# A change to a kernel

A Trainium2 kernel in Tile for eight cores. Each change is traced through the code before it is run; then its result is given, and at the end why.

## The inputs

From the reference program:

~~~python
kernel_name = 'mk_sandwich_d1_jaxref_r8_a65bbf'
~~~

The reference program's inputs, by name, type and shape, before any split over the cores:

~~~text
L0_attn_x: bfloat16 [4, 512, 256]
L0_attn_Wq: bfloat16 [256, 256]
L0_attn_Wk: bfloat16 [256, 256]
L0_attn_Wv: bfloat16 [256, 256]
L0_attn_Wo: bfloat16 [256, 256]
L0_ffn_gate_w: bfloat16 [16, 256]
L0_ffn_expert_gate_up: bfloat16 [16, 352, 256]
L0_ffn_expert_down: bfloat16 [16, 256, 176]
L0_ffn_shared_gate_up: bfloat16 [1408, 256]
L0_ffn_shared_down: bfloat16 [256, 704]
L0_ffn_shared_gate_vec: bfloat16 [1, 256]
~~~

## The kernel

This version passes the check below. Parts that the changes do not touch are left out, as marked.

~~~python
import numpy as np
from concourse import mybir
import concourse.bass as bass
F16 = mybir.dt.float16
BF = mybir.dt.bfloat16
F32 = mybir.dt.float32
I32 = mybir.dt.int32
ACT = mybir.ActivationFunctionType
ALU = mybir.AluOpType
EPS = 1e-5
G8 = [list(range(8))]
NT = 28
def input_shard_spec():
    return {
        "L0_attn_x": (("core_a", "core_b"), None, None),
        "L0_ffn_expert_gate_up": (("core_a", "core_b", "hbm"), None, None),
        "L0_ffn_expert_down": (("core_a", "core_b", "hbm"), None, None),
    }
def _constants():
    ident = np.eye(128, dtype=np.float32)
    perm = np.zeros((128, 256), np.float32)
    for hd in range(8):
        for d in range(16):
            perm[16 * hd + d, 32 * hd + d] = 1.0
            if d % 2 == 0:
                perm[16 * hd + d + 1, 32 * hd + 16 + d] = -1.0
            else:
                perm[16 * hd + d - 1, 32 * hd + 16 + d] = 1.0
    r = np.arange(128)
# ... lines 30 to 41 left out
    for p in range(128):
        d = p % 32
        tab[p] = cos[:, d // 2] if d < 16 else sin[:, (d - 16) // 2]
    by_half = []
    for h in range(2):
# ... lines 47 to 50 left out
class _Plan:
    LAT = 0.17
    FREES = 30.0
    DUR_FREE = {"big": 3, "one": 1, "two": 1}
    def __init__(self):
        self.ops = []
    def add(self, eng, dur, fn, deps=(), alloc=None, free=None, at=0.0, bias=0.0):
        op = {"e": eng, "d": dur, "fn": fn, "deps": [d for d in deps if d is not None], "alloc": alloc, "free": free, "at": at, "b": bias, "i": len(self.ops)}
        self.ops.append(op)
        return op
    def order(self):
        ops = self.ops
        users = [[] for _ in ops]
        for o in ops:
            for d in o["deps"]:
                users[d["i"]].append(o)
        for o in reversed(ops):
            o["rank"] = o["d"] + o["b"] + max([u["rank"] + self.LAT for u in users[o["i"]]], default=0.0)
        busy = {}
        freed = {k: [0.0] * n for k, n in self.DUR_FREE.items()}
        taken = {k: 0 for k in self.DUR_FREE}
        left = list(ops)
        done = []
        while left:
            best = {}
            for o in left:
                if any("t1" not in d for d in o["deps"]):
                    continue
                t = max([o["at"], busy.get(o["e"], 0.0)] + [d["t1"] + (self.LAT if d["e"] != "P" or o["e"] != "P" else 0.0) for d in o["deps"]])
                k = o["alloc"]
                if k:
                    if taken[k] >= len(freed[k]):
                        continue
                    t = max(t, freed[k][taken[k]] + self.LAT)
                best.setdefault(o["e"], []).append((t, o))
            assert best, "no step can start"
            pick = None
            for e, c in best.items():
                t0 = min(t for t, _ in c)
                t, o = max(((t, o) for t, o in c if t <= t0 + 0.05), key=lambda x: (x[1]["rank"] + (self.FREES if x[1]["free"] else 0.0), -x[1]["i"]))
                if pick is None or t < pick[0]:
                    pick = (t, o)
            t, o = pick
            o["t0"], o["t1"] = t, t + o["d"]
            busy[o["e"]] = o["t1"]
            if o["alloc"]:
                taken[o["alloc"]] += 1
            if o["free"]:
                freed[o["free"]].append(o["t1"])
            left.remove(o)
            done.append(o)
        done.sort(key=lambda o: o["t0"])
        return done
def kernel(tc, ins, outs):
    nc = tc.nc
    ET = mybir.EngineType
    with tc.manual_schedule(engines={ET.PE, ET.Activation, ET.DVE}):
        _body(tc, nc, ins, outs)
SUM_LO, SUM_HI = 1e-25, 1e30
NEG = -3.0e38
def _body(tc, nc, ins, outs):
    ET = mybir.EngineType
    c1_np, c2_np, tab_np, hq_np = _constants()
    c1_d = nc.inline_tensor(c1_np, name="c1")
    c2_d = nc.inline_tensor(c2_np, name="c2")
    tab_d = nc.inline_tensor(tab_np, name="rope")
    hq_d = nc.inline_tensor(hq_np, name="rope_half")
    x_d = ins["L0_attn_x"]
    out_d = outs[0]
    with tc.sbuf_pool(name="sb", bufs=1) as sb, tc.sbuf_pool(name="wk", bufs=3) as wk, \
            tc.psum_pool(name="ps", bufs=1) as ps:
        def big(name):
            return ps.tile([128, 2, 512], F32, name=name, tag="big", bufs=3)
        def one(name, tag="one"):
            return ps.tile([128, 512], F32, name=name, tag=tag, bufs=1)
        nc.scalar.preload_act_table_set("natural_log_exp_and_others")
        xt = [sb.tile([128, 2, 256], BF, name="xt%d" % t) for t in range(2)]
        c1 = sb.tile([128, 384], F16, name="c1")
        c2 = sb.tile([128, 216], F16, name="c2")
        tab = sb.tile([128, 512], F16, name="tab")
        wn = {nm: sb.tile([128, 2, 256], BF, name="w" + nm) for nm in ("k", "q", "v", "o")}
        def load_x(t):
            nc.sync.dma_start(out=xt[t][:], in_=x_d[0, 256 * t:256 * t + 256, :].rearrange("(j p) d -> p j d", p=128))
        def load_w(nm, eng):
            eng.dma_start(out=wn[nm][:], in_=ins["L0_attn_W" + nm].rearrange("(b p) i -> p b i", p=128))
# ... lines 136 to 142 left out
        warm = sb.tile([128, 512], BF, name="warm")
        nc.vector.memset(warm[:], 0.0)
        pid = nc.sync.partition_id()
        h = nc.sync.snap(pid % 2)
        hq = sb.tile([128, 320], F16, name="hq")
        nc.sync.dma_start(out=hq[:], in_=hq_d[bass.ds(h, 1)].rearrange("o p c -> (o p) c"))
        dve_h = nc.vector.snap(nc.vector.partition_id() % 2)
        cnt = sb.tile([128, 2], F32, name="cnt")
        onec = sb.tile([128, 1], F32, name="onec")
        flag = sb.tile([1, 1], I32, name="flag")
        an = [sb.tile([128, 16, 32], F16, name="an%d" % t) for t in range(2)]
        aT = [sb.tile([128, 4, 128], F16, name="aT%d" % t) for t in range(2)]
        wop = sb.tile([128, 2, 16, 32], BF, name="wop")
# ... lines 156 to 159 left out
        VA = [sb.tile([128, 2, 16, 32], F16, name="VA%d" % t) for t in range(2)]
        eps = sb.tile([128, 1], F32, name="eps")
        nc.gpsimd.memset(eps[:], EPS)
        nc.gpsimd.dma_start(out=c2[:], in_=c2_d[:, :])
        for t in range(2):
            nc.vector.memset(VA[t][:, :, :, 16:32], 0.0)
            nc.vector.memset(VA[t][:, :, :, 16:17], 1.0)
        gnat = sb.tile([88, 8, 256], BF, name="gnat")
        snat = sb.tile([88, 2, 256], BF, name="snat")
        dnat = sb.tile([128, 2, 2, 176], BF, name="dnat")
        sdnat = sb.tile([128, 2, 96], BF, name="sdnat")
        xq = sb.tile([128, 2, 256], BF, name="xq")
        gw = sb.tile([17, 256], BF, name="gw")
# ... lines 173 to 182 left out
        GS = sb.tile([128, 16, 4, 6], BF, name="GS")
        GA = [sb.tile([128, 16, 4, 11], BF, name="GA%d" % i) for i in range(2)]
        D = [sb.tile([128, 256], BF, name="D%d" % i) for i in range(4)]
        nc.gpsimd.memset(GS[:, 8:16, :, 5], 0.0)
        dre = sb.tile([128, 2, 22, 2, 8], BF, name="dre")
# ... lines 188 to 192 left out
        T = {}
        pl = _Plan()
        add = pl.add
        GB = 25.0
        NSTIR = 0
        U = 1.0 / 2.0
        def pe(cols):
            return cols * U / 1000.0
        def wtile(shape, dt, name, bufs=3):
            return wk.tile(shape, dt, name=name, tag=name, bufs=bufs)
        kept = {}
        def ptile(shape, dt, name):
            if name not in kept:
                kept[name] = sb.tile(shape, dt, name=name)
            return kept[name]
        def rsqrt(var, key, dep):
            def s0():
                T[key, "v"] = ptile([128, 1], F32, "v_" + key)
                nc.vector.tensor_scalar(out=T[key, "v"][:], in0=var(), scalar1=EPS, scalar2=256.0, op0=ALU.add, op1=ALU.mult)
            def s1():
                T[key, 0] = ptile([128, 1], F32, "y0_" + key)
                nc.vector.tensor_scalar(out=T[key, 0][:].bitcast(I32), in0=T[key, "v"][:].bitcast(I32), scalar1=-0.5, scalar2=1597463007.0, op0=ALU.mult, op1=ALU.add)
            def sa(k):
                def f():
                    T[key, "a"] = ptile([128, 1], F32, "a%d_%s" % (k, key))
                    nc.vector.scalar_tensor_tensor(out=T[key, "a"][:], in0=T[key, k][:], scalar=T[key, "v"][:, 0:1], in1=T[key, k][:], op0=ALU.mult, op1=ALU.mult)
                return f
            def sy(k, c):
                def f():
                    T[key, k + 1] = ptile([128, 1], F32, "y%d_%s" % (k + 1, key))
                    nc.vector.scalar_tensor_tensor(out=T[key, k + 1][:], in0=T[key, "a"][:], scalar=c, in1=T[key, k][:], op0=ALU.subtract, op1=ALU.mult)
                return f
            o = add("V", 0.07, s0, [dep])
            o = add("V", 0.07, s1, [o])
            for k, c in ((0, 3.0), (1, 12.0)):
                o = add("V", 0.13, sa(k), [o])
                o = add("V", 0.07, sy(k, c), [o])
            return o
        def ln(src, key, deps):
            def s0():
                T[key, "bs"] = ptile([128, 6], F32, "bs_" + key)
                nc.vector.bn_stats(out=T[key, "bs"][:], in_=src())
            def s1():
                T[key, "mv"] = ptile([128, 2], F32, "mv_" + key)
                nc.vector.bn_aggr(out=T[key, "mv"][:], in_=T[key, "bs"][:])
            o = add("V", 0.335, s0, deps)
            o = add("V", 0.075, s1, [o])
            return rsqrt(lambda: T[key, "mv"][:, 1:2], key, o)
        xn = [sb.tile([128, 2, 256], F16, name="xn%d" % t) for t in range(2)]
        xnT = [sb.tile([128, 2, 256], F16, name="xnT%d" % t) for t in range(2)]
        wT = {nm: [sb.tile([128, 512], BF, name="wT%s%d" % (nm, i)) for i in range(2)] for nm in ("k", "q")}
        wvT = sb.tile([128, 2, 256], BF, name="wvT")
        KT = [[sb.tile([128, 2, 256], F16, name="KT%d%d" % (t, g)) for g in range(2)] for t in range(2)]
        QT = [sb.tile([128, 4, 128], F16, name="QT%d" % t) for t in range(2)]
        mv1 = [sb.tile([128, 2, 2], F32, name="mv1_%d" % t) for t in range(2)]
        QA = [sb.tile([128, 4, 128], F16, name="QA%d" % t) for t in range(2)]
        o_xnT = []
        for t in range(2):
            def stat(j, t=t):
                def f():
                    T["bsx", t, j] = wtile([128, 6], F32, "bs_x", 4)
                    nc.vector.bn_stats(out=T["bsx", t, j][:], in_=xt[t][:, j, :])
                return f
            def aggr(j, t=t):
                return lambda: nc.vector.bn_aggr(out=mv1[t][:, j, :], in_=T["bsx", t, j][:])
            def rs(t=t):
                lv = wtile([128, 2], F32, "lv", 2)
                nc.scalar.activation(out=lv[:], in_=mv1[t][:, :, 1], func=ACT.Ln, bias=eps[:, 0:1])
                T["rs", t] = wtile([128, 2], F32, "rsx", 2)
                nc.scalar.activation(out=T["rs", t][:], in_=lv[:], func=ACT.Exp, scale=-0.5)
            def app(j, t=t):
                return lambda: nc.vector.tensor_scalar(out=xn[t][:, j, :], in0=xt[t][:, j, :], scalar1=mv1[t][:, j, 0:1], scalar2=T["rs", t][:, j:j + 1],
                                                       op0=ALU.subtract, op1=ALU.mult)
            def xtr(t=t):
                T["xp", t] = big("xp")[:, 0, :].bitcast(F16)[:, 0:512].rearrange("p (a b) -> p a b", a=2)
                for jj in range(2):
                    for hh in range(2):
                        nc.tensor.transpose(T["xp", t][:, hh, 128 * jj:128 * jj + 128], xn[t][:, jj, 128 * hh:128 * hh + 128], ident)
            at = (2.4, 3.25)[t]
            st = [add("V", 0.335, stat(j), at=at) for j in range(2)]
            ag = [add("V", 0.075, aggr(j), [st[j]], bias=3.0) for j in range(2)]
            r = add("A", 0.45, rs, ag)
            ap = [add("V", 0.256, app(j), [r]) for j in range(2)]
            xp = add("P", pe(512), xtr, ap, alloc="big")
            o_xnT.append(add("V", 0.331, lambda t=t: nc.vector.tensor_copy(xnT[t][:], T["xp", t]), [xp], free="big"))
        o_wT = {}
        for nm in ("q", "k"):
            def mm(nm=nm):
                T["wp", nm] = big("wp")
                for ih in range(2):
                    for b in range(2):
                        nc.tensor.matmul(T["wp", nm][:, ih, 256 * b:256 * b + 256], lhsT=wn[nm][:, b, 128 * ih:128 * ih + 128], rhs=perm, start=True, stop=True)
            def cp(ih, nm=nm):
                return lambda: nc.scalar.copy(wT[nm][ih][:], T["wp", nm][:, ih, :])
            o = add("P", pe(1024), mm, at=(3.6 if nm == "q" else 4.0), alloc="big")
            c0 = add("A", 0.478, cp(0), [o])
            c1_ = add("A", 0.478, cp(1), [o, c0], free="big")
            o_wT[nm] = [c0, c1_]
        def wvm():
            T["wvp"] = one("wvp", "two")
            wvv = T["wvp"][:].bitcast(F16)
            for b in range(2):
                for ih in range(2):
                    nc.tensor.transpose(wvv[:, 256 * ih + 128 * b:256 * ih + 128 * b + 128], wn["v"][:, b, 128 * ih:128 * ih + 128].bitcast(F16), ident)
        o = add("P", pe(512), wvm, at=6.7, alloc="two", bias=30.0)
        o_wv = add("A", 0.478, lambda: nc.scalar.copy(wvT[:], T["wvp"][:].bitcast(BF)[:, 0:512].rearrange("p (a b) -> p a b", a=2)), [o], free="two")
        o_QT, o_KT, o_VA = [], [[], []], []
        def proj(nm, t):
            def half(hf_):
                def f():
                    if hf_ == 0:
                        T["pr", nm, t] = big(nm + "p")
                    for g in (2 * hf_, 2 * hf_ + 1):
                        for ih in range(2):
                            nc.tensor.matmul(T["pr", nm, t][:, g // 2, 256 * (g % 2):256 * (g % 2) + 256], lhsT=wT[nm][ih][:, 128 * g:128 * g + 128],
                                             rhs=xnT[t][:, ih, :], start=(ih == 0), stop=(ih == 1))
                return f
            a = add("P", pe(1024), half(0), o_wT[nm] + [o_xnT[t]], alloc="big")
            return add("P", pe(1024), half(1), [a])
        for t in range(2):
            def qmul(t=t):
                src = T["pr", "q", t][:].rearrange("p b (a c g) -> p g (b a) c", a=2, g=2)[:, bass.ds(dve_h, 1)].rearrange("p o a c -> p (o a) c")
                nc.vector.tensor_tensor(out=QA[t][:], in0=src, in1=hq[:, 128 * t:128 * t + 128].unsqueeze(1).to_broadcast([128, 4, 128]), op=ALU.mult)
            def qfold(t=t):
                T["qs", t] = one("qs")
                nc.tensor.matmul(T["qs", t][:], lhsT=fold, rhs=QA[t][:].rearrange("p a b -> p (a b)"), start=True, stop=True)
            def kmul(g, t=t):
                return lambda: nc.vector.tensor_tensor(out=KT[t][g][:], in0=T["pr", "k", t][:, g, :].rearrange("p (a c) -> p a c", a=2),
                                                       in1=tab[:, 256 * t:256 * t + 256].unsqueeze(1).to_broadcast([128, 2, 256]), op=ALU.mult)
            def vmm(t=t):
                T["vp", t] = one("vp")
                for j in range(2):
                    for ih in range(2):
                        nc.tensor.matmul(T["vp", t][:, 256 * j:256 * j + 256], lhsT=xnT[t][:, ih, 128 * j:128 * j + 128], rhs=wvT[:, ih, :], start=(ih == 0), stop=(ih == 1))
# ... lines 327 to 335 left out
        def shp():
            T["sp"] = one("sp_", "two")
            sv = T["sp"][:].bitcast(F16).rearrange("p (a b) -> p a b", a=2)
            for hh in range(2):
                for gu in range(2):
                    nc.tensor.transpose(sv[:, 0, 256 * hh + 88 * gu:256 * hh + 88 * gu + 88], snat[:, gu, 128 * hh:128 * hh + 128].bitcast(F16), ident[0:88, 0:88])
                nc.tensor.transpose(sv[0:96, 1, 128 * hh:128 * hh + 128], sdnat[:, hh, :].bitcast(F16), ident)
        def shc(hh):
            def f():
                ssrc = T["sp"][:].bitcast(BF).rearrange("p (a b) -> p a b", a=2)[:, 0, 256 * hh:256 * hh + 176].rearrange("p (g q) -> p g q", g=2)
                nc.vector.tensor_copy(GS[:, :, 2 * hh:2 * hh + 2, 0:5], ssrc[:, :, 0:80].rearrange("p g (m q) -> p q g m", m=5))
                nc.vector.tensor_copy(GS[:, 0:8, 2 * hh:2 * hh + 2, 5], ssrc[:, :, 80:88].rearrange("p g q -> p q g"))
            return f
        def shd():
            nc.vector.tensor_copy(D[3][0:96, :], T["sp"][:].bitcast(BF).rearrange("p (a b) -> p a b", a=2)[0:96, 1, 0:256])
# ... lines 351 to 354 left out
        def gph(hh):
            def f():
                T["gp", hh] = one("gp", "two")
                gv = T["gp", hh][:].bitcast(F16)
                for j in range(8):
                    nc.tensor.transpose(gv[:, 88 * j:88 * j + 88], gnat[:, j, 128 * hh:128 * hh + 128].bitcast(F16), p88)
            return f
        def gcp(grp, hh):
            def f():
                src = T["gp", hh][:].bitcast(BF)[:, 0:704].rearrange("p (j r e c) -> p r e j c", j=8, r=2, e=2)
                dst = GA[grp][:, :, 2 * hh:2 * hh + 2, :].rearrange("p (e j) g t -> p e j (g t)", e=2)
                nc.vector.tensor_copy(dst, src[:, grp])
            return f
# ... lines 368 to 373 left out
        def dcopy():
            for hh in range(2):
                nc.gpsimd.tensor_copy(dre[:, hh], dnat[:, hh].rearrange("p e (t j) -> p t e j", j=8))
        def dtr():
            T["dp"] = one("dp", "two")[:]
            dv = T["dp"].bitcast(F16)
            for gr in range(3):
                n = (128, 128, 96)[gr]
                for hh in range(2):
                    src = dre[:, hh].rearrange("p t e j -> p (t e j)")[:, 128 * gr:128 * gr + n].bitcast(F16)
                    nc.tensor.transpose(dv[0:n, 256 * gr + 128 * hh:256 * gr + 128 * hh + 128], src, ident)
            for hh in range(2):
                nc.tensor.transpose(dv[:, 768 + 32 * hh:768 + 32 * hh + 17], gw[:, 128 * hh:128 * hh + 128].bitcast(F16), ident[0:17, 0:17])
        def dcp(gr):
            n = (128, 128, 96)[gr]
            return lambda: nc.vector.tensor_copy(D[gr][0:n, :], T["dp"].bitcast(BF)[0:n, 256 * gr:256 * gr + 256])
        gwT = sb.tile([128, 2, 17], BF, name="gwT")
        o = add("G", 0.85, dcopy, at=6.4)
        o = add("P", pe(768), dtr, [o], alloc="two", bias=GB)
        def gwc():
            nc.vector.tensor_copy(gwT[:], T["dp"].bitcast(BF)[:, 768:832].rearrange("p (a b) -> p a b", a=2)[:, :, 0:17])
# ... lines 395 to 399 left out
        GSall = sb.tile([128, 8 * 16, 4, 6], BF, name="GSall")
        GAall = [sb.tile([128, 8 * 16, 4, 11], BF, name="GAall%d" % i) for i in range(2)]
        DS = sb.tile([128, 6, 256], BF, name="DS")
        DA = sb.tile([128, 8, 256], BF, name="DA")
        DB = sb.tile([128, 8, 256], BF, name="DB")
        DC = sb.tile([128, 6, 256], BF, name="DC")
        def send_weights():
            gpat = "R p c -> S p R c"
            dpat = "R (t p) f -> S (R p) t f"
            def gop(dst, src):
                return (dst[:].rearrange("p (r q) a t -> p r (q a t)", r=8), src[:].rearrange("p q a t -> p (q a t)"), gpat, dst)
            sends = [gop(GSall, GS), (DS[:], D[3][0:96, :], dpat, DS), gop(GAall[0], GA[0]), (DA[:], D[0][:], dpat, DA),
                     gop(GAall[1], GA[1]), (DB[:], D[1][:], dpat, DB), (DC[:], D[2][0:96, :], dpat, DC)]
            with tc.collective(replica_groups=G8, shared_outs=[s_[3][:] for s_ in sends], sems=7) as cc:
                incs = [cc.remote_dma_broadcast_einops(d, s_, remote_sem=cc.sems[i], repeat=pat, sizes={"p": 16} if pat is dpat else None) for i, (d, s_, pat, _) in enumerate(sends)]
                for i, s_ in enumerate(sends):
                    cc.wait_inc(cc.sems[i], incs[i], acquire=[s_[3][:]])
        nop = lambda: None
        x_GS = add("X", 2.1, nop, [o_GS])
# ... lines 419 to 425 left out
        def w_gu(t, k, hh):
            if t >= 22:
                return GSall[:, :, 2 * hh + k, t - 22]
            return GAall[t // 11][:, :, 2 * hh + k, t % 11]
        def w_d(t):
            if t >= 22:
                return DS[:, t - 22, :]
            return (DA, DB, DC)[t // 8][:, t % 8, :]
        def x_up(t):
            return x_GS if t >= 22 else (x_G0, x_G1)[t // 11]
        def x_down(t):
            return x_DS if t >= 22 else (x_DA, x_DB, x_DC)[t // 8]
        WoT = sb.tile([128, 4, 256], BF, name="WoT")
        def wpad():
            nc.gpsimd.tensor_copy(wop[:, :, :, 0:16], wn["o"][:].rearrange("p b (h d) -> p b h d", d=16))
        def wom():
            T["op"] = one("op_", "two")
            ov = T["op"][:].bitcast(F16)
            for b in range(2):
                for g in range(4):
                    nc.tensor.transpose(ov[:, 256 * g + 128 * b:256 * g + 128 * b + 128], wop[:, b, 4 * g:4 * g + 4, :].rearrange("p h d -> p (h d)").bitcast(F16), ident)
        def woc():
            nc.vector.tensor_copy(WoT[:].rearrange("p a b -> p (a b)"), T["op"][:].bitcast(BF))
        o = add("G", 0.85, wpad, at=7.3)
        o = add("P", 0.5, wom, [o], alloc="two", bias=10.0)
        o_wo = add("V", 0.66, woc, [o], free="two")
        NB = {0: (128, 64), 1: (128, 128, 128, 64)}
        W = {0: 192, 1: 448}
        def att_pair(t, i):
            g, pr = i // 2, i % 2
            def f():
                sx = T["sx", t, i] = big("sx")
                for kb in range(len(NB[t])):
                    n = NB[t][kb]
                    for j in range(2):
                        rows = slice(64 * pr + 32 * j, 64 * pr + 32 * j + 32)
                        nc.tensor.matmul(sx[:, j, 128 * kb:128 * kb + n], lhsT=KT[kb // 2][g // 2][rows, g % 2, 128 * (kb % 2):128 * (kb % 2) + 128], rhs=QT[t][rows, g, 128 - n:128],
                                         start=True, stop=True, tile_position=(64 * pr + 32 * j, 0))
            return f
        def att_exp(t, i):
            def f():
                px = T["px", t, i] = wtile([128, 2, W[t]], BF, "px%d" % t, 8)
                nc.scalar.activation(out=px[:], in_=T["sx", t, i][:, :, 0:W[t]], func=ACT.Exp)
            return f
        def att_mask(t, i):
            def f():
                px = T["px", t, i]
                vx = px[:, :, W[t] - 192:W[t]].rearrange("p i (a c) -> p i a c", c=64)[:, :, 0:3:2, :]
                nc.vector.tensor_tensor(out=vx, in0=vx, in1=mask.unsqueeze(1).unsqueeze(1).to_broadcast([128, 2, 2, 64]), op=ALU.mult)
            return f
        def att_pv(t, g):
            def f():
                if g == 0:
                    T["po", t] = one("po%d" % t)
                po = T["po", t]
                nb = len(NB[t])
                for kb in range(nb):
                    n = NB[t][kb]
                    for j in range(4):
                        hd = 4 * g + j
                        nc.tensor.matmul(po[32 * j:32 * j + 32, 128 * g + 128 - n:128 * g + 128], lhsT=VA[kb // 2][:, kb % 2, hd, :], rhs=T["px", t, hd // 2][:, j % 2, 128 * kb:128 * kb + n],
                                         start=(kb == 0), stop=(kb == nb - 1), skip_group_check=True, tile_position=(0, 32 * j))
            return f
        x1 = [sb.tile([128, 256], F32, name="x1_%d" % t) for t in range(2)]
        x1c = [sb.tile([128, 256], F32, name="x1c_%d" % t) for t in range(2)]
        xn2T = [sb.tile([128, 2, 128], F16, name="xn2T%d" % t) for t in range(2)]
        cwsg = [sb.tile([128, 2, 128], BF, name="cwsg%d" % t) for t in range(2)]
        o_x2, o_cw, o_x1c, o_po, o_exp, o_ok, o_res = [], [], [], [], [], [], {}
        def attention(t, prev):
            pvs = None
            for g in range(4):
                ms = []
                for i in (2 * g, 2 * g + 1):
                    deps = [o_QT[t], o_KT[0][g // 2]] + ([o_KT[1][g // 2]] if t else []) + [prev]
                    prev = add("P", (0.15, 0.35)[t], att_pair(t, i), deps, alloc="big", bias=(4.0, 0.0)[t])
                    e = add("A", (0.371, 0.798)[t], att_exp(t, i), [prev], free="big")
                    o_exp.append(e)
                    ms.append(add("V", 0.2, att_mask(t, i), [e]))
                pvs = add("P", (0.25, 0.5)[t], att_pv(t, g), ms + [o_VA[0]] + ([o_VA[1]] if t else []) + ([pvs] if pvs else []), alloc=(None if pvs else "one"))
            o_po.append(pvs)
            return prev
        def mid(t):
            key = "m%d" % t
            def n_1():
                T[key, "pT"] = wtile([128, 16, 32], F32, "pT", 2)
                nc.vector.transpose(out=T[key, "pT"][:].rearrange("p a b -> p (a b)"), in_=T["po", t][:])
            def n0():
                T[key, "rc"] = wtile([128, 16], F32, "rc", 2)
                nc.vector.reciprocal(out=T[key, "rc"][:], in_=T[key, "pT"][:, :, 16])
            def n1():
                nc.vector.tensor_tensor(out=an[t][:, :, 0:16], in0=T[key, "pT"][:, :, 0:16], in1=T[key, "rc"][:].unsqueeze(2).to_broadcast([128, 16, 16]), op=ALU.mult)
            def n4():
                nc.vector.transpose(out=aT[t][:].rearrange("p a b -> p (a b)"), in_=an[t][:].rearrange("p a b -> p (a b)"))
            def n2():
                T[key, "cl"] = wtile([128, 16], F32, "cl", 2)
                nc.vector.tensor_scalar(out=T[key, "cl"][:], in0=T[key, "pT"][:, :, 16], scalar1=SUM_LO, scalar2=SUM_HI, op0=ALU.max, op1=ALU.min)
            def n3():
                T[key, "eq"] = wtile([128, 16], F32, "eq", 2)
                nc.vector.scalar_tensor_tensor(out=T[key, "eq"][:], in0=T[key, "cl"][:], scalar=1.0, in1=T[key, "pT"][:, :, 16], op0=ALU.mult, op1=ALU.is_equal, accum_out=cnt[:, t:t + 1])
            o = ot = add("V", 0.66, n_1, [o_po[t]], free="one")
            o = add("V", 0.17, n0, [o])
            o = add("V", 0.335, n1, [o])
            o = add("V", 0.6, n4, [o])
            n = add("V", 0.1, n2, [ot])
            o_ok.append(add("V", 0.1, n3, [n]))
            return o
        def wo_ln(t, o):
            key = "m%d" % t
            first = len(pl.ops)
            def tr(src, name):
                def f():
                    T[key, name] = one("tp", "two")[:].bitcast(F16)
                    for kk in range(2):
                        nc.tensor.transpose(T[key, name][:, 128 * kk:128 * kk + 128], T[key, src][:, 128 * kk:128 * kk + 128], ident)
                return f
            def wo():
                T[key, "wo"] = one("wo", "two")
                for kk in range(4):
                    nc.tensor.matmul(T[key, "wo"][:, 0:256], lhsT=aT[t][:, kk, :], rhs=WoT[:, kk, :], start=(kk == 0), stop=(kk == 3))
            o = add("P", 0.85, wo, o + [o_wo], alloc="two", bias=(0.0, 12.0)[t])
            o = ln(lambda: T[key, "wo"][:, 0:256], "a" + key, [o])
            def res():
                nc.vector.scalar_tensor_tensor(out=x1[t][:], in0=T[key, "wo"][:, 0:256], scalar=T["a" + key, 2][:, 0:1], in1=xq[:, t, :], op0=ALU.mult, op1=ALU.add)
            o_res[t] = o = add("V", 0.396, res, [o], free="two")
            o = ln(lambda: x1[t][:], "b" + key, [o])
            def nrm():
                T[key, "xn2"] = ptile([128, 256], F16, "xn2_" + key)
                nc.vector.tensor_scalar(out=T[key, "xn2"][:], in0=x1[t][:], scalar1=T["b" + key, "mv"][:, 0:1], scalar2=T["b" + key, 2][:, 0:1], op0=ALU.subtract, op1=ALU.mult)
            o = add("V", 0.32, nrm, [o])
            o = add("P", pe(256), tr("xn2", "tp2"), [o], alloc="two")
            o = add("V", 0.2, lambda: nc.vector.tensor_copy(xn2T[t][:], T[key, "tp2"][:, 0:256].rearrange("p (a b) -> p a b", a=2)), [o], free="two")
            o_x2.append(o)
            def c0():
                T[key, "mr"] = ptile([128, 1], F32, "mr_" + key)
                nc.vector.tensor_tensor(out=T[key, "mr"][:], in0=T["a" + key, "mv"][:, 0:1], in1=T["a" + key, 2][:], op=ALU.mult)
            def c1f():
                nc.vector.tensor_scalar(out=x1c[t][:], in0=x1[t][:], scalar1=T[key, "mr"][:, 0:1], scalar2=None, op0=ALU.subtract)
            o = add("V", 0.07, c0, [o_res[t]])
            o_x1c.append(add("V", 0.263, c1f, [o]))
            return pl.ops[first:]
        def router(t, o):
            key = "m%d" % t
            def r0():
                T[key, "lg"] = one("lg", "two")
                for kk in range(2):
                    nc.tensor.matmul(T[key, "lg"][:, 0:17], lhsT=xn2T[t][:, kk, :], rhs=gwT[:, kk, :], start=(kk == 0), stop=(kk == 1))
            def r1():
                T[key, "l"] = wtile([128, 17], F32, "l", 2)
                nc.vector.tensor_copy(T[key, "l"][:], T[key, "lg"][:, 0:17])
            def r2():
                T[key, "m8"] = wtile([128, 8], F32, "m8", 2)
                nc.vector.max(out=T[key, "m8"][:], in_=T[key, "l"][:, 0:16])
            def r3():
                ls = T[key, "ls"] = wtile([128, 17], F32, "ls", 2)
                nc.vector.tensor_scalar(out=ls[:, 16:17], in0=T[key, "l"][:, 16:17], scalar1=-1.0, scalar2=None, op0=ALU.mult)
                nc.vector.tensor_scalar(out=ls[:, 0:16], in0=T[key, "l"][:, 0:16], scalar1=T[key, "m8"][:, 0:1], scalar2=None, op0=ALU.subtract)
            def r4():
                T[key, "e"] = wtile([128, 17], F32, "e", 2)
                nc.scalar.activation(out=T[key, "e"][:], in_=T[key, "ls"][:], func=ACT.Tanh, scale=0.5)
            def r5():
                m4 = T[key, "m4"] = wtile([128, 8], F32, "m4", 2)
                nc.vector.tensor_copy(m4[:, 0:4], T[key, "m8"][:, 0:4])
                nc.vector.memset(m4[:, 4:8], 3.0e38)
            def r6():
                T[key, "rl"] = wtile([128, 16], F32, "rl", 2)
                nc.vector.match_replace(out=T[key, "rl"][:], in_to_replace=T[key, "m4"][:], in_values=T[key, "l"][:, 0:16], imm_value=-3.0e38)
            def r7():
                T[key, "sel"] = wtile([128, 16], F32, "sel", 2)
                nc.vector.tensor_tensor(out=T[key, "sel"][:], in0=T[key, "rl"][:], in1=T[key, "l"][:, 0:16], op=ALU.not_equal)
            def r8():
                dn = T[key, "dn"] = wtile([128, 16], F32, "dn", 2)
                sg = T[key, "sg"] = wtile([128, 1], F32, "sg", 2)
                nc.vector.tensor_scalar(out=dn[:], in0=T[key, "e"][:, 0:16], scalar1=-1.0, scalar2=1.0, op0=ALU.mult, op1=ALU.add)
                nc.vector.tensor_scalar(out=sg[:], in0=T[key, "e"][:, 16:17], scalar1=-0.5, scalar2=0.5, op0=ALU.mult, op1=ALU.add)
            def r9():
                T[key, "rd"] = wtile([128, 16], F32, "rd", 2)
                nc.vector.reciprocal(out=T[key, "rd"][:], in_=T[key, "dn"][:])
            def r10():
                T[key, "ex"] = wtile([128, 16], F32, "ex", 2)
                nc.vector.scalar_tensor_tensor(out=T[key, "ex"][:], in0=T[key, "e"][:, 0:16], scalar=1.0, in1=T[key, "rd"][:], op0=ALU.add, op1=ALU.mult)
            def r11():
                T[key, "sgx"] = wtile([128, 128], F16, "sgx", 2)
                nc.vector.tensor_copy(T[key, "sgx"][:], T[key, "sg"][:].to_broadcast([128, 128]))
            def r12():
                T[key, "w"] = wtile([128, 16], F32, "w", 2)
                T[key, "sm"] = wtile([128, 1], F32, "sm", 2)
                nc.vector.scalar_tensor_tensor(out=T[key, "w"][:], in0=T[key, "sel"][:], scalar=1.0, in1=T[key, "ex"][:], op0=ALU.mult, op1=ALU.mult, accum_out=T[key, "sm"][:])
            def r13():
                T[key, "rr"] = wtile([128, 1], F32, "rr", 2)
                nc.vector.reciprocal(out=T[key, "rr"][:], in_=T[key, "sm"][:])
            def r14():
                T[key, "cwx"] = wtile([128, 128], F16, "cwx", 2)
                nc.vector.tensor_scalar(out=T[key, "cwx"][:].rearrange("p (e j) -> p e j", j=8), in0=T[key, "w"][:].unsqueeze(2).to_broadcast([128, 16, 8]),
                                        scalar1=T[key, "rr"][:, 0:1], scalar2=None, op0=ALU.mult)
            def r15():
                T[key, "cp"] = one("cp", "two")[:].bitcast(F16)
                nc.tensor.transpose(T[key, "cp"][:, 128:256], T[key, "sgx"][:], ident)
                nc.tensor.transpose(T[key, "cp"][:, 0:128], T[key, "cwx"][:], ident)
            o = add("P", 0.1, r0, o + [o_gw], alloc="two")
            o1 = add("V", 0.08, r1, [o], free="two")
            o2 = add("V", 0.085, r2, [o1])
            o = add("V", 0.2, r3, [o2])
            o4 = add("A", 0.108, r4, [o, o_exp[-1]])
            o5 = add("V", 0.14, r5, [o2])
            o5 = add("V", 0.085, r6, [o5])
            o5 = add("V", 0.085, r7, [o5])
            o8 = add("V", 0.145, r8, [o4])
            o = add("V", 0.17, r9, [o8])
            o = add("V", 0.085, r10, [o])
            o11 = add("V", 0.135, r11, [o8])
            o = add("V", 0.085, r12, [o, o5])
            o = add("V", 0.075, r13, [o])
            o = add("V", 0.196, r14, [o])
            o = add("P", 0.13, r15, [o, o11], alloc="two")
            o_cw.append(add("V", 0.2, lambda: nc.vector.tensor_copy(cwsg[t][:], T[key, "cp"][:, 0:256].rearrange("p (a b) -> p a b", a=2)), [o], free="two"))
        prev = attention(0, None)
        attention(1, prev)
        o_silu = add("A", 1.283, lambda: nc.scalar.preload_act_table_set("silu_and_others"), [o_exp[-1]], bias=30.0)
        n_0 = mid(0)
        n_1 = mid(1)
        steps = wo_ln(0, [n_0])
        def stir():
            w_ = big("stir")
            for b in range(2):
                nc.tensor.matmul(w_[:, b, :], lhsT=warm[:, 0:128], rhs=warm[:], start=True, stop=True)
        o = o_po[1]
        for _ in range(NSTIR):
            o = add("P", 0.5, stir, [o], alloc="big", free="big")
        def ck0():
            T["ck"] = one("ck", "two")
            for t in range(2):
                nc.tensor.matmul(T["ck"][0:1, 0:1], lhsT=cnt[:, t:t + 1], rhs=onec[:], start=(t == 0), stop=(t == 1))
        def ck1():
            nc.vector.tensor_scalar(out=flag[:], in0=T["ck"][0:1, 0:1], scalar1=-4096.0, scalar2=None, op0=ALU.add)
        o = add("P", 0.1, ck0, o_ok, alloc="two")
        o = add("V", 0.07, ck1, [o], free="two")
        def careful():
            nc.scalar.preload_act_table_set("natural_log_exp_and_others")
            M = sb.tile([128, 256], F32, name="M")
            mt = one("mt", "two")[:].bitcast(F16)
            nc.vector.memset(M[0:64, 128:256], NEG)
            nc.vector.memset(M[64:128, 0:128], 0.0)
            nc.tensor.transpose(mt[0:64, 0:128], mask, ident)
            nc.tensor.transpose(mt[64:128, 128:256], mask, ident, tile_position=(0, 64))
            for b in range(2):
                r, c = slice(64 * b, 64 * b + 64), slice(128 * b, 128 * b + 128)
                nc.vector.tensor_scalar(out=M[r, c], in0=mt[r, c], scalar1=-NEG, scalar2=NEG, op0=ALU.mult, op1=ALU.add)
            su = sb.tile([128, 2, 16], F32, name="su")
            mx = sb.tile([128, 2, 16], F32, name="mx")
            for t in range(2):
                nk = 256 * t + 256
                P = sb.tile([128, 16, nk], F16, name="P%d" % t, tag="P")
                for hd in range(16):
                    g, rows = hd // 4, slice(32 * (hd % 4), 32 * (hd % 4) + 32)
                    sc = one("sc")
                    for k in range(t + 1):
                        nc.tensor.matmul(sc[:, 256 * k:256 * k + 256], lhsT=QT[t][rows, g, :], rhs=KT[k][g // 2][rows, g % 2, :], start=True, stop=True, tile_position=(rows.start, 0))
                    sm = wtile([128, 512], F32, "c_s", 1)
                    if t:
                        nc.vector.tensor_copy(sm[:, 0:256], sc[:, 0:256])
                    nc.vector.tensor_tensor(out=sm[:, nk - 256:nk], in0=sc[:, nk - 256:nk], in1=M[:], op=ALU.add)
                    nc.vector.tensor_reduce(out=mx[:, t, hd:hd + 1], in_=sm[:, 0:nk], axis=mybir.AxisListType.X, op=ALU.max, negate=True)
                    nc.scalar.activation(out=P[:, hd, :], in_=sm[:, 0:nk], func=ACT.Exp, bias=mx[:, t, hd:hd + 1], accum_out=su[:, t, hd:hd + 1])
                nc.vector.reciprocal(out=su[:, t], in_=su[:, t])
                with tc.For_i(0, 16, iteration_sync="reg_based") as hd:
                    p1 = wtile([128, 512], F16, "c_p", 1)
                    nc.vector.tensor_copy(p1[:, 0:nk], P[:, bass.ds(hd, 1), :].rearrange("p o k -> p (o k)"))
                    v1 = wtile([128, 4, 16], F16, "c_v", 2)
                    for k in range(t + 1):
                        nc.vector.tensor_copy(v1[:, 2 * k:2 * k + 2, :], VA[k][:, :, bass.ds(hd, 1), 0:16].rearrange("p b o d -> p b (o d)"))
                    pt = one("pt", "two")[:].bitcast(F16)
                    for b in range(nk // 128):
                        nc.tensor.transpose(pt[:, 128 * b:128 * b + 128], p1[:, 128 * b:128 * b + 128], ident)
                    pT = wtile([128, 512], F16, "c_t", 1)
                    nc.vector.tensor_copy(pT[:, 0:nk], pt[:, 0:nk])
                    ov = one("ov", "two")
                    for b in range(nk // 128):
                        nc.tensor.matmul(ov[:, 0:16], lhsT=pT[:, 128 * b:128 * b + 128], rhs=v1[:, b, :], start=(b == 0), stop=(b == nk // 128 - 1))
                    s1 = wtile([128, 1], F32, "c_s1", 2)
                    nc.vector.tensor_copy(s1[:], su[:, t, bass.ds(hd, 1)])
                    dst = an[t][:, bass.ds(hd, 1), 0:16].rearrange("p o d -> p (o d)")
                    nc.vector.tensor_scalar(out=dst, in0=ov[:, 0:16], scalar1=s1[:, 0:1], scalar2=None, op0=ALU.mult)
            for t in range(2):
                at = one("c_at", "two")[:].bitcast(F16)
                for g in range(4):
                    nc.tensor.transpose(at[:, 128 * g:128 * g + 128], an[t][:, 4 * g:4 * g + 4, :].rearrange("p h d -> p (h d)"), ident)
                nc.vector.tensor_copy(aT[t][:].rearrange("p a b -> p (a b)"), at[:, 0:512])
            for s_ in steps:
                if s_.get("out"):
                    s_["fn"]()
            nc.scalar.preload_act_table_set("silu_and_others")
        def branch():
            v = nc.values_load(flag[0:1, 0:1], engines=mybir.ALL_ENGINES, skip_runtime_bounds_check_because="only compared with zero")
            with tc.If(v != 0, preferred_fallthrough_block=False):
                was = dict(T)
                careful()
                T.clear()
                T.update(was)
        o_if = add("B", 0.4, branch, [o, n_1, o_silu, o_res[0]])
        router(0, [o_if, o_x2[0]])
        steps1 = wo_ln(1, [n_1, o_if])
        router(1, [o_x2[1]])
        quads = [(22, 23, 24, 25), (26, 27, 0, 1)] + [tuple(range(2 + 4 * i, 6 + 4 * i)) for i in range(5)]
        def up(k):
            t, q = k // 7, quads[k % 7]
            def f():
                gu = T["gu", k] = big("gu")
                for b in range(2):
                    for ti, tile in enumerate(q):
                        for hh in range(2):
                            nc.tensor.matmul(gu[:, b, 128 * ti:128 * ti + 128], lhsT=w_gu(tile, b, hh), rhs=xn2T[t][:, hh, :], start=(hh == 0), stop=(hh == 1))
            return f
        def silu(k):
            def f():
                T["hs", k] = wtile([128, 512], BF, "hs", 12)
                nc.scalar.activation(out=T["hs", k][:], in_=T["gu", k][:, 0, :], func=ACT.Silu)
            return f
        def mul(k):
            def f():
                T["ht", k] = wtile([128, 4, 128], BF, "ht", 12)
                nc.vector.tensor_tensor(out=T["ht", k][:].rearrange("p a b -> p (a b)"), in0=T["gu", k][:, 1, :], in1=T["hs", k][:], op=ALU.mult)
            return f
        def scale(k, eng):
            t, qi = k // 7, k % 7
            def f():
                h2 = T["h2", k] = wtile([128, 4, 128], BF, "h2", 12)
                for (a, b, which) in (((0, 4, 1),), ((0, 2, 1), (2, 4, 0)))[qi] if qi < 2 else ((0, 4, 0),):
                    eng.tensor_tensor(out=h2[:, a:b, :], in0=T["ht", k][:, a:b, :], in1=cwsg[t][:, which, :].unsqueeze(1).to_broadcast([128, b - a, 128]), op=ALU.mult)
            return f
        def down(k):
            t, qi = k // 7, k % 7
            def f():
                if qi == 0:
                    T["y", t] = one("y%d" % t, ("one", "two")[t])
                for ti, tile in enumerate(quads[qi]):
                    nc.tensor.matmul(T["y", t][:, 0:256], lhsT=T["h2", k][:, ti, :], rhs=w_d(tile), start=(qi == 0 and ti == 0), stop=(qi == 6 and ti == 3))
            return f
        o_y = []
        pu = pd = None
        for k in range(14):
            t, q = k // 7, quads[k % 7]
            pu = add("P", pe(2048), up(k), [pu, o_send, o_if, o_x2[t]] + [x_up(i) for i in q], alloc="big")
            s_ = add("A", 0.478, silu(k), [pu, o_exp[-1]])
            m_ = add("V", 0.602, mul(k), [s_], free="big")
            if k >= 5 and k % 2 == 0:
                c_ = add("G", 1.15, scale(k, nc.gpsimd), [m_, o_cw[t], x_DC])
            else:
                c_ = add("V", 0.37, scale(k, nc.vector), [m_, o_cw[t]])
            pd = add("P", pe(1024), down(k), [pd, c_, o_send] + [x_down(i) for i in q], alloc=(("one", "two")[t] if k % 7 == 0 else None))
            if k % 7 == 6:
                o_y.append(pd)
        every = [sb.tile([128, 8, 256], BF, name="every%d" % t) for t in range(2)]
        def fin_norm(t, rs):
            def f():
                T["t0", t] = wtile([128, 256], F32, "t0", 2)
                nc.vector.tensor_scalar(out=T["t0", t][:], in0=T["y", t][:, 0:256], scalar1=T["f%d" % t, "mv"][:, 0:1], scalar2=rs()[:, 0:1], op0=ALU.subtract, op1=ALU.mult)
            return f
        def fin_out(t):
            def f():
                ob = wtile([128, 256], BF, "ob", 2)
                nc.vector.tensor_tensor(out=ob[:], in0=T["t0", t][:], in1=x1c[t][:], op=ALU.add)
                with tc.collective(replica_groups=G8, shared_outs=[every[t][:]], sems=1) as cc:
                    inc = cc.remote_dma_broadcast_einops(every[t][:], ob[:], remote_sem=cc.sems[0], repeat="R p f -> S p R f")
                    cc.wait_inc(cc.sems[0], inc, acquire=[every[t][:]])
                nc.sync.dma_start(out=out_d[:, :, :].rearrange("b (t p h) d -> t p b (h d)", t=2, h=2)[t],
                                  in_=every[t][:].rearrange("p (b h) d -> p b (h d)", h=2))
            return f
        o = ln(lambda: T["y", 0][:, 0:256], "f0", [o_y[0]])
        o = add("V", 0.33, fin_norm(0, lambda: T["f0", 2]), [o], free="one")
        add("V", 0.26, fin_out(0), [o, o_x1c[0]])
        o_ld = add("A", 1.283, lambda: nc.scalar.preload_act_table_set("natural_log_exp_and_others"), [s_])
        def fs0():
            T["f1", "bs"] = wtile([128, 6], F32, "bs_f1")
            nc.vector.bn_stats(out=T["f1", "bs"][:], in_=T["y", 1][:, 0:256])
        def fs1():
            T["f1", "mv"] = wtile([128, 2], F32, "mv_f1")
            nc.vector.bn_aggr(out=T["f1", "mv"][:], in_=T["f1", "bs"][:])
        def frs():
            lv = wtile([128, 1], F32, "lvf")
            nc.scalar.activation(out=lv[:], in_=T["f1", "mv"][:, 1:2], func=ACT.Ln, bias=eps[:, 0:1])
            T["f1", "rs"] = wtile([128, 1], F32, "rsf")
            nc.scalar.activation(out=T["f1", "rs"][:], in_=lv[:], func=ACT.Exp, scale=-0.5)
        o = add("V", 0.335, fs0, [o_y[1]])
        o = add("V", 0.075, fs1, [o])
        o = add("A", 0.45, frs, [o, o_ld])
        o = add("V", 0.33, fin_norm(1, lambda: T["f1", "rs"]), [o], free="two")
        add("V", 0.26, fin_out(1), [o, o_x1c[1]])
        wps = big("wps")
        for i in range(7):
            nc.tensor.matmul(wps[:, 0, :], lhsT=warm[:, 0:128], rhs=warm[:], start=True, stop=True)
        for o in pl.order():
            o["fn"]()
            o["out"] = True
~~~

## The check

Each version is built for the chip and then run in the instruction-level simulator with its race detector on. The run must end, and the outputs must be finite and agree with the reference within bounds. A version can fail by a data race, a semaphore race, a deadlock, NaN or inf, wrong values, a read of memory that it has not written, or a refusal by the build. The simulator fills memory that was never written with NaN and refuses most reads of bytes that still belong to an earlier tile. Tile gives a tile its slot at its first write; tiles of one tag take their slots in the order in which the code first writes them, while other ready work may be reordered; a deadlock over slots is found when the kernel is built.

## Change 1, to the kernel above

~~~diff
--- before.py
+++ after.py
@@ -228,7 +228,14 @@
                 o = add("V", 0.13, sa(k), [o])
                 o = add("V", 0.07, sy(k, c), [o])
             return o
-        def ln(src, key, deps):
+        def rsqrt_act(var, key, dep):
+            def s0():
+                lv = ptile([128, 1], F32, "lv_" + key)
+                nc.scalar.activation(out=lv[:], in_=var(), func=ACT.Ln, bias=eps[:, 0:1])
+                T[key, 2] = ptile([128, 1], F32, "rs_" + key)
+                nc.scalar.activation(out=T[key, 2][:], in_=lv[:], func=ACT.Exp, scale=-0.5)
+            return add("A", 0.42, s0, [dep])
+        def ln(src, key, deps, act=False):
             def s0():
                 T[key, "bs"] = ptile([128, 6], F32, "bs_" + key)
                 nc.vector.bn_stats(out=T[key, "bs"][:], in_=src())
@@ -237,7 +244,7 @@
                 nc.vector.bn_aggr(out=T[key, "mv"][:], in_=T[key, "bs"][:])
             o = add("V", 0.335, s0, deps)
             o = add("V", 0.075, s1, [o])
-            return rsqrt(lambda: T[key, "mv"][:, 1:2], key, o)
+            return (rsqrt_act if act else rsqrt)(lambda: T[key, "mv"][:, 1:2], key, o)
         xn = [sb.tile([128, 2, 256], F16, name="xn%d" % t) for t in range(2)]
         xnT = [sb.tile([128, 2, 256], F16, name="xnT%d" % t) for t in range(2)]
         wT = {nm: [sb.tile([128, 512], BF, name="wT%s%d" % (nm, i)) for i in range(2)] for nm in ("k", "q")}
@@ -490,7 +497,7 @@
         x1c = [sb.tile([128, 256], F32, name="x1c_%d" % t) for t in range(2)]
         xn2T = [sb.tile([128, 2, 128], F16, name="xn2T%d" % t) for t in range(2)]
         cwsg = [sb.tile([128, 2, 128], BF, name="cwsg%d" % t) for t in range(2)]
-        o_x2, o_cw, o_x1c, o_po, o_exp, o_ok, o_res = [], [], [], [], [], [], {}
+        o_x2, o_cw, o_x1c, o_po, o_exp, o_ok, o_res, o_rs2 = [], [], [], [], [], [], {}, {}
         def attention(t, prev):
             pvs = None
             for g in range(4):
@@ -539,15 +546,16 @@
                         nc.tensor.transpose(T[key, name][:, 128 * kk:128 * kk + 128], T[key, src][:, 128 * kk:128 * kk + 128], ident)
                 return f
             def wo():
-                T[key, "wo"] = one("wo", "two")
+                T[key, "wo"] = one("wo", ("two", "one")[t])
                 for kk in range(4):
                     nc.tensor.matmul(T[key, "wo"][:, 0:256], lhsT=aT[t][:, kk, :], rhs=WoT[:, kk, :], start=(kk == 0), stop=(kk == 3))
-            o = add("P", 0.85, wo, o + [o_wo], alloc="two", bias=(0.0, 12.0)[t])
-            o = ln(lambda: T[key, "wo"][:, 0:256], "a" + key, [o])
+            o = add("P", 0.85, wo, o + [o_wo], alloc=("two", "one")[t], bias=(0.0, 12.0)[t])
+            o = ln(lambda: T[key, "wo"][:, 0:256], "a" + key, [o], t == 0)
             def res():
                 nc.vector.scalar_tensor_tensor(out=x1[t][:], in0=T[key, "wo"][:, 0:256], scalar=T["a" + key, 2][:, 0:1], in1=xq[:, t, :], op0=ALU.mult, op1=ALU.add)
-            o_res[t] = o = add("V", 0.396, res, [o], free="two")
-            o = ln(lambda: x1[t][:], "b" + key, [o])
+            o_res[t] = o = add("V", 0.396, res, [o], free=("two", "one")[t])
+            o = ln(lambda: x1[t][:], "b" + key, [o], t == 0)
+            o_rs2[t] = o
             def nrm():
                 T[key, "xn2"] = ptile([128, 256], F16, "xn2_" + key)
                 nc.vector.tensor_scalar(out=T[key, "xn2"][:], in0=x1[t][:], scalar1=T["b" + key, "mv"][:, 0:1], scalar2=T["b" + key, 2][:, 0:1], op0=ALU.subtract, op1=ALU.mult)
@@ -625,7 +633,7 @@
             o1 = add("V", 0.08, r1, [o], free="two")
             o2 = add("V", 0.085, r2, [o1])
             o = add("V", 0.2, r3, [o2])
-            o4 = add("A", 0.108, r4, [o, o_exp[-1]])
+            o4 = add("A", 0.108, r4, [o, o_silu])
             o5 = add("V", 0.14, r5, [o2])
             o5 = add("V", 0.085, r6, [o5])
             o5 = add("V", 0.085, r7, [o5])
@@ -640,17 +648,16 @@
             o_cw.append(add("V", 0.2, lambda: nc.vector.tensor_copy(cwsg[t][:], T[key, "cp"][:, 0:256].rearrange("p (a b) -> p a b", a=2)), [o], free="two"))
         prev = attention(0, None)
         attention(1, prev)
-        o_silu = add("A", 1.283, lambda: nc.scalar.preload_act_table_set("silu_and_others"), [o_exp[-1]], bias=30.0)
         n_0 = mid(0)
         n_1 = mid(1)
         steps = wo_ln(0, [n_0])
+        o_silu = add("A", 1.283, lambda: nc.scalar.preload_act_table_set("silu_and_others"), [o_exp[-1], o_rs2[0]], bias=30.0)
         def stir():
             w_ = big("stir")
-            for b in range(2):
-                nc.tensor.matmul(w_[:, b, :], lhsT=warm[:, 0:128], rhs=warm[:], start=True, stop=True)
+            nc.tensor.matmul(w_[:, 0, :], lhsT=warm[:, 0:128], rhs=warm[:], start=True, stop=True)
         o = o_po[1]
         for _ in range(NSTIR):
-            o = add("P", 0.5, stir, [o], alloc="big", free="big")
+            o = add("P", 0.3, stir, [o], alloc="big", free="big")
         def ck0():
             T["ck"] = one("ck", "two")
             for t in range(2):
@@ -713,7 +720,8 @@
             for s_ in steps:
                 if s_.get("out"):
                     s_["fn"]()
-            nc.scalar.preload_act_table_set("silu_and_others")
+            if o_silu.get("out"):
+                nc.scalar.preload_act_table_set("silu_and_others")
         def branch():
             v = nc.values_load(flag[0:1, 0:1], engines=mybir.ALL_ENGINES, skip_runtime_bounds_check_because="only compared with zero")
             with tc.If(v != 0, preferred_fallthrough_block=False):
@@ -721,7 +729,7 @@
                 careful()
                 T.clear()
                 T.update(was)
-        o_if = add("B", 0.4, branch, [o, n_1, o_silu, o_res[0]])
+        o_if = add("B", 0.4, branch, [o, n_1, o_res[0]])
         router(0, [o_if, o_x2[0]])
         steps1 = wo_ln(1, [n_1, o_if])
         router(1, [o_x2[1]])
@@ -765,7 +773,7 @@
         for k in range(14):
             t, q = k // 7, quads[k % 7]
             pu = add("P", pe(2048), up(k), [pu, o_send, o_if, o_x2[t]] + [x_up(i) for i in q], alloc="big")
-            s_ = add("A", 0.478, silu(k), [pu, o_exp[-1]])
+            s_ = add("A", 0.478, silu(k), [pu, o_silu])
             m_ = add("V", 0.602, mul(k), [s_], free="big")
             if k >= 5 and k % 2 == 0:
                 c_ = add("G", 1.15, scale(k, nc.gpsimd), [m_, o_cw[t], x_DC])
~~~

### Trace

1. Hunks in order.
 - `rsqrt_act` is new: Ln then Exp on the scalar engine, into `lv_`/`rs_` tiles, stored as `T[key, 2]`.
 - `ln` gains `act`.
 - A dict `o_rs2` is added.
 - `wo_ln`: `wo` of t=1 moves from PSUM tag "two" to "one" (alloc, tile and free). Both `ln` calls of t=0 use the scalar engine.
 - `r4` now depends on `o_silu`, not `o_exp[-1]`.
 - `o_silu` moves after `wo_ln(0)` and also depends on `o_rs2[0]`.
 - `stir` shrinks.
 - `careful` reloads the silu set only if `o_silu` is already out.
 - `o_if` loses `o_silu`.
 - `silu(k)` depends on `o_silu`.

2. Are the values the same? The old chain takes v = 256(var+eps). `(a-3)*y` gives -2 times a Newton step, and `(a-12)*y` brings the factor to 16, so the result is 16/sqrt(256(var+eps)) = 1/sqrt(var+eps). The new one is exp(-0.5·ln(var+eps)), the same number. `T["am0", 2]` and `T["bm0", 2]` are written by `s0` before `res`, `c0` and `nrm` read them. `eps` is set by `nc.gpsimd.memset(eps[:], EPS)`. Operands are SBUF fp32 `[128,1]`, legal for an ACTIVATE.

3. Is the right table active? The Trainium skill (ScalarE: Activation LUTs) says that `natural_log_exp_and_others` holds both functions, and that a function missing from the active set gives wrong data without a fault. `o_silu` waits for `o_exp[-1]` and for `o_rs2[0]`, which follows the first `rsqrt_act`. Tanh and every Silu wait for `o_silu`. In `careful` the Ln/Exp set is loaded first, and the silu set is restored exactly if the main path had loaded it. The tables agree on both paths.

4. Names and `stir`. `router` reads `o_silu` when called, after its assignment. `NSTIR = 0`, so `stir` is never added. Space: t=0 drops six small tiles per key and adds two, so SBUF does not grow.

5. Tag "one" for `wo` of t=1. `po1` is freed by the transpose in `mid(1)`, before `n_1`. `wo(1)` needs `n_1` and `o_if`. `y0` needs `o_if` as well, through `up(0)`. If `y0` takes the slot first, `fin_norm(0)` frees it without needing anything of t=1. There is no cycle, and `sc` in `careful` finds "one" free.

6. Tag "two" at the branch. `careful` writes `mt = one("mt", "two")`, with one slot. A "two" tile written before the branch and last read after it can never be released in time. Which tile can straddle it? `ck` is freed by `ck1`, a dependency of `o_if`; `wo(0)` by `res`, also one. `lg` comes after `o_if`. That leaves `tp2` of t=0: written by `tr`, read by the `xn2T` copy. `o_if` depends on neither, so the plan's times decide.

7. When does the first `rsqrt_act` run? On engine "A" it competes with the exps of t=1, which carry `free="big"`, so +30. Rank of `o_silu`: 30 + 1.28 + about 15 of downstream, near 47; `rsqrt_act` of "am0" comes to about 49.5. An exp of t=1 leads through `mid(1)`, `o_if` and `wo(1)` (bias 12) to about 38, plus 30 = 68. With three "big" slots and pairs of 0.35 against exps of 0.798, an exp is ready each time the engine is free. So the scalar norm of t=0 is pushed behind the last exp. Call its end 0.

8. Times from there, LAT 0.17.
 - `rsqrt_act` a: 0 to 0.42; `res` 0.59 to 0.99; `bn_stats` b 1.16 to 1.49.
 - last mask to 0.37; `pv` 0.54 to 1.04; `n_1` transpose of t=1 1.49 to 2.15.
 - `bn_aggr` b to 2.23; `rsqrt_act` b 2.40 to 2.82; `o_silu` follows at 2.99.
 - `c0` to 2.30; `n0` 2.32 to 2.49; `n2` to 2.59; `c1f` to 2.85; `n1` to 3.19.
 - At 3.19 `n3` and `nrm` are both ready. `n3` ranks higher (it leads to `o_if` and the bias of 12): to 3.29.
 - `n4` could start at 3.36, more than 0.05 later, so `nrm` runs 3.29 to 3.61.
 - `ck0` takes "two" at 3.46; `tr` is not ready until 3.78 and finds the slot taken.
 - `n4` 3.61 to 4.21; `ck1` 4.21 to 4.28, freeing "two".

9. What starts next? `tr` starts at `freed[k][taken[k]] + self.LAT`, the end of `ck1` plus 0.17 = 4.45. `o_if` starts at `d["t1"] + LAT` of its last dependency, which is that same `ck1`: also 4.45, the same float sum. The pick uses `t < pick[0]`, so the engine first entered in `best` keeps a tie. `left` is in index order and `tr` was added in `wo_ln(0)`, before `o_if`, so "P" is entered before "B". `tr` goes first; the sort by `t0` is stable. The copy can start only near 4.75, after `tr` (0.128) and LAT. Emission order: `tr`, `branch`, copy.

10. Does it hang on small shifts of these times? The tie needs that `ck0` takes the slot before `tr`, that `nrm` runs before `ck1` and that `ck1` comes after `n4`; the first follows from `n3` beating `nrm`, the second from `nrm` running before `n4`, the last from `ck1` becoming ready while `n4` runs. If `tr` had come first, `ck0` would have waited for the copy and the branch would be safe. Before the change the t=0 norm ran on the vector engine during the exps, so `tp2` was gone early.

11. Consequence. Inside the `If`, `mt` must take the slot of "two" that `tp2` holds; the release of `tp2` waits for the `xn2T` copy, which is traced after the `If`. As `s_.get("out")` is true for `tr`, `careful` would also run `tr` again, into a new tile of tag "two". The tensor engine's write waits for a copy that stands behind the block: a cycle over slots, found at build.

12. Weighing. Values, tables and tag "one" close. The one fault is the branch emitted between `tr` and its copy, with the single "two" slot held. It rests on a hand-run plan, with start times before the last exp estimated, so some doubt remains. `_constants` is partly left out and has no part in it. The forecast is a deadlock over the "two" slot, at build.

Verdict before the run: it deadlocks (chance of passing: 32 in 100).

### Result

The version deadlocked.

~~~text
concourse.bass_interp.DeadlockException: Deadlock detected!
Tile mt_738 (needed by I-735, BassTileConditionalBlock from kernel.py::727) is waiting for a slot of tag 'two' of pool 'ps' (bufs=1); all of that tag's slots are held by tp_725.
If the tiles on a line above must be live at the same time, raise bufs= for their tag or give some of them another tag.
Core 0, ins I-1067, InstTensorCopy from kernel.py::564 deadlocked waiting for instruction I-735, BassTileConditionalBlock from kernel.py::727 to start in instruction I-1067
Core 0, ins I-1069, InstMatmult from kernel.py::551 deadlocked waiting for instruction I-1045, InstTensorCopy from kernel.py::719 to complete in instruction I-1069
Core 0, ins I-1069, InstMatmult from kernel.py::551 deadlocked waiting for instruction I-735, BassTileConditionalBlock from kernel.py::727 to start in instruction I-1069
Core 0, ins I-1069, InstMatmult from kernel.py::551 deadlocked waiting for instruction I-994, InstMatmult from kernel.py::689 to start in instruction I-1069
Core 0, ins I-1070, InstMatmult from kernel.py::551 deadlocked waiting for instruction I-1045, InstTensorCopy from kernel.py::719 to complete in instruction I-1070
Core 0, ins I-1070, InstMatmult from kernel.py::551 deadlocked waiting for instruction I-994, InstMatmult from kernel.py::689 to start in instruction I-1070
Core 0, ins I-1070, InstMatmult from kernel.py::551 deadlocked waiting for instruction I-1069, InstMatmult from kernel.py::551 to start in instruction I-1070
Core 0, ins I-1071, InstMatmult from kernel.py::551 deadlocked waiting for instruction I-1070, InstMatmult from kernel.py::551 to start in instruction I-1071
Core 0, ins I-1071, InstMatmult from kernel.py::551 deadlocked waiting for instructio
~~~

## Trying a fix

Steps 6, 9 and 11 found this fault: `mt_738`, needed by block `I-735`, waits for tag 'two', held by `tp_725`; the copy `I-1067` stands behind `I-735`. Here the branch is made to wait for that copy, `o_x2[0]`, which also protects the slot against `tp2` should the planned times shift.

~~~diff
--- before.py
+++ after.py
@@ -730,5 +730,5 @@
                 T.clear()
                 T.update(was)
-        o_if = add("B", 0.4, branch, [o, n_1, o_res[0]])
+        o_if = add("B", 0.4, branch, [o, n_1, o_res[0], o_x2[0]])
         router(0, [o_if, o_x2[0]])
         steps1 = wo_ln(1, [n_1, o_if])
~~~

`tr` and the `xn2T` copy must now be emitted before the branch, so `mt` finds tag 'two' free; `careful` then replays both in order. `o_x2[0]` depends on nothing after `o_if`, so no cycle arises, and no space is added. The plan's order changes, and the left-out users of 'two' or a fault hidden behind the deadlock, such as the table state after the `If`, remain the risk. The closed chain outweighs it. Chance of passing: 85 in 100.

The patched version passed the check.

The run confirms that putting the copy ahead of the branch removes the deadlock; it shows nothing of the planned times, and the patched version was not run on a chip. The patch cures the fault with the order that was missing and keeps the whole change. It gives up any overlap of `wo_ln(1)`, which waits for `o_if`, with that copy. Adding `o_x2[0]` to the dependencies of `ck0` would serve as well (not run).

## Why change 1 failed

The deciding rule comes from the check's text, the message and the kernel's `tc.manual_schedule`: tiles of one tag are first written in the order of the code, a held slot returns only after its tile's last use, here the `xn2T` copy, and the vector engine, which the manual schedule lists, issues its instructions in the order written. Here that copy stood behind the block that needed the slot.

The passing kernel had the same missing dependency. There the vector-engine norm likely finished early enough; only the plan's times protected it.

On a chip. The build stops while the instructions are being ordered, so no program exists and nothing reaches a chip.

The trace in hindsight. The forecast was right, by the real cause. Steps 6, 9 and 11 decided it, and they hold as to the order. The result settles step 12's doubt on that point; it does not confirm the times.

Guesses were the ranks in step 7 ("near 47", "about 38"), the claim that the norm falls behind the last exp, and step 10's account of the old timing; no run shows these times. Step 7's "about 38" also leaves out, for the last exp, that it leads to `o_silu`: with the 47 that the step gives `o_silu`, that exp ranks near 48 before the 30 is added, which only strengthens the order argued there. Step 6's list of "two" tiles omits `wvp`, `sp_`, `gp`, `dp` and `op_`, whose steps are partly in left-out lines; the message makes that gap harmless. The pass of the patched version showed no second fault.

To carry over. When a change shifts the times of a kernel ordered by a planned schedule, here by moving work to another engine, check every block that allocates from a one-slot tag. For each other tile of that tag, a dependency, rather than a planned time, should put its last reader before the block or its first write after the block.
